# A change to a kernel

A Trainium2 kernel in raw Bass. Each change is traced through the code before it is run; then its result is given, and at the end why.

## The inputs

From the reference program:

~~~python
kernel_name = 'mk_prb_d1_jaxref_r4_4b6281'
~~~

The reference program's inputs, by name, type and shape:

~~~text
L0_attn_hidden_states: float32 [1, 2048, 512]
L0_attn_in_proj_w: float32 [2048, 512]
L0_attn_conv_w: float32 [1024, 4]
L0_attn_conv_b: float32 [1024]
L0_attn_x_proj_w: float32 [64, 1024]
L0_attn_dt_proj_w: float32 [1024, 32]
L0_attn_dt_proj_b: float32 [1024]
L0_attn_A: float32 [1024, 16]
L0_attn_D: float32 [1024]
L0_attn_out_proj_w: float32 [512, 1024]
L0_ffn_gate_w: float32 [64, 512]
L0_ffn_w_gate: float32 [64, 512, 352]
L0_ffn_w_up: float32 [64, 512, 352]
L0_ffn_w_down: float32 [64, 352, 512]
L0_ffn_sw_gate: float32 [512, 704]
L0_ffn_sw_up: float32 [512, 704]
L0_ffn_sw_down: float32 [704, 512]
~~~

## The kernel

This version passes the check below. Parts that the changes do not touch are left out, as marked.

~~~python
from contextlib import ExitStack
import concourse.bass as bass
from concourse import mybir
F32 = mybir.dt.float32
I32 = mybir.dt.int32
U32 = mybir.dt.uint32
ALU = mybir.AluOpType
ACT = mybir.ActivationFunctionType
AX = mybir.AxisListType.X
P = 128
T, H = 2048, 512
KH = H // P
CH = 512
NCH = T // CH
TJ = CH // P
DI, NS, RANK, TAPS = 1024, 16, 32, 4
ND = DI // P
STEPS = NCH * ND
E, TOPK, CAP, I = 64, 6, 64, 352
NP = E // 2
ISH = 704
NI = (ISH + P - 1) // P
ITAIL = ISH - (NI - 1) * P
IK = [(0, 128), (128, 128), (256, 96)]
XS = H + E
ROWS = T + CAP
# ... lines 27 to 33 stand in the diff
        def sb(name, shape, dt=F32):
            return ctx.enter_context(nc.sbuf_tensor(name, shape, dt))
        def ps(name, shape):
            return ctx.enter_context(nc.psum_tensor(name, shape, F32))
        def sem(name):
# ... lines 39 to 45 stand in the diff
        cb = sb("conv_b", [P, ND])
        stats = sb("ln_stats", [P, TJ, 6])
        mv = sb("ln_mean_var", [P, TJ, 2])
        vare = sb("ln_var_eps", [P, TJ])
        mhalf = sb("minus_half", [P, TJ])
        rstd = sb("ln_rstd", [P, TJ])
        xs = sb("xn_scores", [P, TJ, XS])
# ... lines 53 to 63 left out
        tioi = sb("token_rank_i", [P, NCH * TJ], I32)
        tio = sb("token_rank", [P, NCH * TJ])
# ... lines 66 to 70 left out
        V = sb("rank_T", [E, T])
        lst = sb("slot_rank", [E, CAP])
        lt1 = sb("slot_tmp1", [E, CAP])
        lt2 = sb("slot_tmp2", [E, CAP])
        lidx = sb("slot_token", [E, CAP])
        lid2 = sb("slot_token_pairs", [NP, 2 * CAP])
        xr = sb("conv_in", [P, ND, CH + TAPS - 1])
# ... lines 78 to 83 stand in the diff
        pS = ps("p_small", [P, CH])
        lg = pS[:, 0:TJ * E].rearrange("p (j e) -> p j e", j=TJ)
        pV = pS[0:E, :]
        pL_gather = pIn[0][:, 0:NP]
        pL_scatter = pIn[1][0:CAP, 0:E]
        s_x, s_w = sem("x_loaded"), sem("weights_loaded")
        s_const, s_ident = sem("constants_set"), sem("identity_set")
        s_var, s_rstd, s_xn = sem("var_ready"), sem("rstd_ready"), sem("xn_ready")
        s_xT, s_xnT = sem("xT_in_psum"), sem("xnT_ready")
        s_lps, s_lT, s_lg = sem("logitsT_in_psum"), sem("logitsT_ready"), sem("logits_in_psum")
        s_sh, s_ex, s_sc = sem("shift_ready"), sem("exp_ready"), sem("scores_ready")
        s_val, s_vps, s_V = sem("rank_ready"), sem("rankT_in_psum"), sem("rankT_ready")
# ... lines 96 to 133 stand in the diff
        @block.gpsimd
        def _(pool):
            pool.memset(zero[:, :], 0.0).then_inc(s_z, 1)
            pool.memset(ident[:, :], 0.0).then_inc(s_ident, 1)
# ... lines 138 to 142 left out
            pool.iota(tioi[:, :], [[-P, NCH * TJ]], base=T, channel_multiplier=-1).then_inc(s_const, 1)
            pool.iota(sioi[:, :], [[1, CAP]], base=0, channel_multiplier=0).then_inc(s_const, 1)
            pool.sem_inc(s_xns, 16)
            pool.sem_inc(s_xts, 16)
            pool.wait_ge(s_const, 1)
            with pool.Fori(0, NCH) as c:
# ... lines 149 to 151 left out
        def _(dve):
            dve.memset(xr[:, :, CH:CH + TAPS - 1], 0.0).then_inc(s_conv, ND)
# ... lines 154 to 157 left out
            PRE, PER = 3, TJ + TJ + 1 + 1 + 1 + TJ + TJ + 1 + TOPK + 1 + ND * (TAPS - 2)
            with dve.Fori(0, NCH) as c:
                done = [0]
                def chain(ins):
                    done[0] += 1
                    return ins.then_inc(s_dve, 1)
                def settled(apart=False):
                    dve.wait_ge(s_dve, PER * c + (PRE + done[0]))
                    if apart:
                        dve.sem_inc(s_past, 1)
                settled()
                dve.wait_ge(s_x, 32)
                for j in range(TJ):
                    chain(dve.bn_stats(stats[:, j, :], x[:, bass.ds(c * TJ + j, 1), :].rearrange("p a h -> p (a h)")))
# ... lines 172 to 181 left out
                def conv(d):
                    for k in range(TAPS - 1):
# ... lines 184 to 187 left out
                        ins = dve.scalar_tensor_tensor(acc[:, d % 2, :], xr[:, d, k:k + CH], cw[:, d, k:k + 1],
# ... lines 189 to 204 left out
                dve.sem_inc(s_past, 1)
                for j in range(TJ):
                    chain(dve.max(m8[:, j, :], xs[:, j, H:XS]))
                settled(apart=True)
                for j in range(TJ):
                    chain(dve.max_index(ix[:, j, :], m8[:, j, :], xs[:, j, H:XS]))
# ... lines 211 to 220 left out
                dve.tensor_tensor(val[:, :, :], chosen[:, :, :],
                                  tio[:, bass.ds(c * TJ, TJ)].unsqueeze(2).to_broadcast([P, TJ, E]), ALU.mult).then_inc(s_val, 1)
# ... lines 223 to 225 left out
            base, n = PRE + PER * NCH, 0
            dve.wait_ge(s_V, NCH)
# ... lines 228 to 237 left out
            dve.scalar_tensor_tensor(lt2[:, :], lst[:, :], 0.0, lt1[:, :], ALU.is_gt, ALU.mult).then_inc(s_dve, 1)
            dve.wait_ge(s_dve, base + n + 2)
            dve.scalar_tensor_tensor(lidx[:, :], sio[:, :], float(T), lt2[:, :], ALU.add, ALU.subtract).then_inc(s_dve, 1)
# ... lines 241 to 245 left out
            dve.tensor_copy(gidx[:, NP:], pL_gather[:, 0:1]).then_inc(s_idx, 1)
            dve.tensor_copy(sidx[:, 1:], pL_scatter).then_inc(s_idx, 1)
            dve.tensor_copy(sidx[:, 0:1], pL_scatter[:, 0:1]).then_inc(s_idx, 1)
# ... lines 249 to 255 stand in the diff
                act.wait_ge(s_xT, c + 1)
                act.activation(xnT[:, :, bass.ds(c * CH, CH)], pT[:, :, :], ACT.Copy).then_inc(s_xnT, 1)
                act.wait_ge(s_lps, c + 1)
                act.activation(lT[:, :], pL[:, :], ACT.Copy).then_inc(s_lT, 1)
                act.wait_ge(s_halo, c + 1)
# ... lines 261 to 272 stand in the diff
                act.activation(ex[:, :, :], sh[:, :, :], ACT.Exp).then_inc(s_ex, 1)
                for d in range(2, ND):
# ... lines 275 to 308 stand in the diff
                pe.sem_inc(s_past, 1)
# ... lines 310 to 317 stand in the diff
                    ins = pe.transpose(pV[:, j * P:(j + 1) * P], val[:, j, :], ident[:, :])
                ins.then_inc(s_vps, 1)
                for d in range(ND):
                    pe.wait_ge(s_xt, ND * c + (d + 1))
# ... lines 322 to 329 stand in the diff
def stage2(nc, io, keep):
    with ExitStack() as ctx:
        def sb(name, shape, dt=F32):
            return ctx.enter_context(nc.sbuf_tensor(name, shape, dt))
        def ps(name, shape):
            return ctx.enter_context(nc.psum_tensor(name, shape, F32))
        def sem(name):
            return ctx.enter_context(nc.semaphore(name))
        xnT, ident, gidx, sidx = keep["xnT"], keep["ident"], keep["gidx"], keep["sidx"]
        Bb = sb("B_bcast", [P, NS, CH])
        Cb = sb("C_bcast", [P, NS, CH])
# ... lines 341 to 350 stand in the diff
        zr, zl = sb("dt_relu", [P, CH]), sb("dt_ln", [P, CH])
        dt = sb("dt", [P, 2, CH])
# ... lines 353 to 359 stand in the diff
        xg = sb("tokens_of_pair", [P, 2, XS])
        xgT = sb("tokens_T", [P, KH, P])
        sg = sb("silu_g", [P, I])
        hh = sb("expert_h", [P, I])
        hT = sb("expert_h_T", [P, len(IK), P])
        yo = sb("expert_y", [P, 2, H])
        wsc = sb("score_of_slot", [P, STEPS + 2])
        gi = sb("gather_rows", [P, 2], I32)
        si = sb("scatter_rows", [CAP, 2, 2], I32)
        hps = ps("p_state", [P, 2, GS, CH])
        pY = ps("p_y", [P, CH])
        pG, pU = ps("p_g", [P, CH]), ps("p_u", [P, CH])
        pM = ps("p_misc", [P, CH])
        s_par = sem("params_loaded")
        s_tile = [sem(f"tile_loaded{u}") for u in range(2)]
        s_B = [sem(f"B_loaded{q}") for q in range(4)]
        s_C = [sem(f"C_loaded{q}") for q in range(4)]
        s_wg, s_wu, s_wd = sem("w_gate_loaded"), sem("w_up_loaded"), sem("w_down_loaded")
        s_xg = [sem(f"tokens_gathered{u}") for u in range(2)]
        s_yz = sem("zero_rows_set")
        s_gi, s_si = sem("gather_rows_set"), sem("scatter_rows_set")
        s_sa, s_sb = sem("scattered_a"), sem("scattered_b")
        s_dtps, s_zr, s_za, s_ze, s_zl, s_dt, s_dtx = (sem("dt_in_psum"), sem("dt_relu_ready"), sem("dt_abs_ready"), sem("dt_exp_ready"),
# ... lines 383 to 390 stand in the diff
        s_yd, s_g, s_gst, s_c0 = sem("y_skip_ready"), sem("gated_ready"), sem("gated_stored"), sem("carry_cleared")
        wg_v = io["w_gate"].rearrange("n a (p k) i -> n p a k i", k=KH)
        wu_v = io["w_up"].rearrange("n a (p k) i -> n p a k i", k=KH)
        block = ctx.enter_context(nc.Block())
        @block.sync
        def _(sp):
            sp.dma_start(A[:, :, :], io["A"]).then_inc(s_par, 16)
            sp.dma_start(Dp[:, :], io["D"]).then_inc(s_par, 16)
            sp.dma_start(dtb[:, :], io["dt_b"]).then_inc(s_par, 16)
            def load_tile(c, d):
                u = d % 2
# ... lines 402 to 408 stand in the diff
            load_tile(0, 0)
            sp.sem_inc(s_gst, 32)
            with sp.Fori(0, NCH) as c:
                for d in range(ND):
                    i = ND * c + d
                    if d == 0:
                        for q in range(4):
                            sp.wait_ge(s_dbx, NG * ND * c + 2 * (q + 1))
                            load_bc(Bb, 0, c, q, s_B)
                            sp.wait_ge(s_hc, NG * ND * c + 2 * (q + 1))
                            load_bc(Cb, NS, c, q, s_C)
                    for w, w_v, s_used, s_loaded in ((wg, wg_v, s_gps, s_wg), (wu, wu_v, s_ups, s_wu)):
                        sp.wait_ge(s_used, i + 1)
                        sp.dma_start(w[:, :, :, :], w_v[i]).then_inc(s_loaded, 16)
                    sp.wait_ge(s_g, i + 1)
                    sp.dma_start(io["g_d"][i], gb[:, 1 - d % 2, :]).then_inc(s_gst, 16)
                    load_tile(c, d + 1)
            sp.wait_ge(s_g, STEPS + 1)
            sp.dma_start(io["g_d"][STEPS], gb[:, 1, :]).then_inc(s_gst, 16)
            sp.wait_ge(s_gst, 16 * (STEPS + 3))
            sp.wait_ge(s_tile[0], 64 * (STEPS // 2 + 1))
        @block.gpsimd
        def _(pool):
            pool.sem_inc(s_dbx, NG)
            pool.memset(yo[:, :, :], 0.0).then_inc(s_yz, 1)
            pool.iota(si[:, :, :], [[0, 2], [0, 2]], base=T, channel_multiplier=1).then_inc(s_si, 1)
            pool.wait_ge(s_yz, 1)
            pool.dma_start(io["moe_a"][T:ROWS, :], yo[0:CAP, 0, :]).then_inc(s_sa, 16)
            pool.dma_start(io["moe_b"][T:ROWS, :], yo[0:CAP, 0, :]).then_inc(s_sb, 16)
            def gather(n, u):
                pool.tensor_copy(gi[:, u:u + 1], gidx[:, n:n + 1] if isinstance(n, int) else gidx[:, bass.ds(n, 1)]).then_inc(s_gi, 1)
                pool.wait_ge(s_gi, n + 1)
                pool.sem_inc(s_past, 1)
                pool.indirect_dma_start(xg[:, u, :], None, io["xn_d"],
                                        bass.IndirectOffsetOnAxis(ap=gi[:, u:u + 1].bitcast(U32), axis=0)).then_inc(s_xg[u], 16)
            def scatter(n, u, last=False):
                pool.wait_ge(s_yo, n + 1)
                pool.wait_ge(s_sa, 16 * n + 16)
                pool.wait_ge(s_sb, 16 * n + 16)
                if not last:
                    for a in range(2):
                        at = n + NP * a
                        col = sidx[:, at:at + 1] if isinstance(n, int) else sidx[:, bass.ds(at, 1)]
                        pool.tensor_copy(si[:, 1 - u, a:a + 1], col).then_inc(s_si, 1)
                pool.wait_ge(s_si, 2 * n + (1 if last else 3))
                pool.sem_inc(s_past, 1)
                for a, (acc, s_s) in enumerate(((io["moe_a"], s_sa), (io["moe_b"], s_sb))):
                    pool.indirect_dma_start(acc, bass.IndirectOffsetOnAxis(ap=si[:, u, a:a + 1].bitcast(U32), axis=0),
                                            yo[CAP * a:CAP * a + CAP, u, :], None, compute_op=ALU.add).then_inc(s_s, 16)
            gather(0, 0)
            with pool.Fori(0, NCH) as c:
                with pool.Fori(0, ND // 2) as j:
                    for u in range(2):
                        i = ND * c + (2 * j + u)
                        pool.wait_ge(s_dtx, i + 1)
                        for g in range(NG):
                            if g % 2 == 0:
                                pool.wait_ge(s_B[g // 2], 16 * c + 16)
                            pool.wait_ge(s_scan, NG * i + (g + 1))
                            pool.tensor_tensor(dbx[:, g % 2, :, :], dtx[:, u, :].unsqueeze(1).to_broadcast([P, GS, CH]),
                                               Bb[:, GS * g:GS * g + GS, :], ALU.mult).then_inc(s_dbx, 1)
                            if g == GATHER_AT:
                                pool.wait_ge(s_xT, i + 1)
                                gather(i + 1, 1 - u)
                            if g == SCATTER_AT:
                                scatter(i, u)
            scatter(STEPS, 0)
            scatter(STEPS + 1, 1, last=True)
            pool.wait_ge(s_sa, 16 * (STEPS + 3))
            pool.wait_ge(s_sb, 16 * (STEPS + 3))
        @block.vector
        def _(dve):
# ... lines 481 to 487 stand in the diff
            def next_dt(n, u, half):
                dve.wait_ge(s_zl, n + 1)
                dve.tensor_tensor(dt[:, u, :], zr[:, :], zl[:, :], ALU.add).then_inc(s_dt, 1)
                dve.wait_ge(s_dt, n + 2)
                dve.wait_ge(s_tile[u], 64 * half)
                dve.tensor_tensor(dtx[:, u, :], dt[:, u, :], xt[:, u, :], ALU.mult).then_inc(s_dtx, 1)
            def skip_and_gate(n, u, d):
# ... lines 495 to 503 stand in the diff
                    for u in range(2):
                        i = ND * c + (2 * j + u)
                        half = ND // 2 * c + (j + 1)
                        for g in range(NG):
                            dve.wait_ge(s_dA, NG * i + (g + 1))
                            dve.wait_ge(s_dbx, NG * i + (NG + g + 1))
                            for s in range(GS):
                                n = GS * g + s
                                ins = dve.tensor_tensor_scan(
                                    hps[:, g % 2, s, :], hps[:, g % 2, s, :], dbx[:, g % 2, s, :],
                                    carry[:, bass.ds(i, 1), n:n + 1].rearrange("p a b -> p (a b)"), ALU.mult, ALU.add)
                            ins.then_inc(s_scan, 1)
                            dve.wait_ge(s_scan, NG * i + (g + 3))
                            dve.wait_ge(s_sum, NG * i + max(g, 1))
                            if g % 2 == 0:
# ... lines 519 to 536 stand in the diff
                act.wait_ge(s_dtps, n + 1)
                act.wait_ge(s_dt, n + 1)
                b = dtb[:, d:d + 1] if isinstance(d, int) else dtb[:, bass.ds(d, 1)]
                act.activation(zr[:, :], pM[:, :], ACT.Relu, bias=b)
                act.activation(zl[:, :], pM[:, :], ACT.Abs, bias=b).then_inc(s_za, 1)
                act.wait_ge(s_za, n + 1)
                act.activation(zl[:, :], zl[:, :], ACT.Exp, scale=-1.0).then_inc(s_ze, 1)
                act.wait_ge(s_ze, n + 1)
                act.activation(zl[:, :], zl[:, :], ACT.Ln, bias=1.0).then_inc(s_zl, 1)
            def weight_outputs(n, u):
                col = wsc[:, n:n + 1] if isinstance(n, int) else wsc[:, bass.ds(n, 1)]
                act.wait_ge(s_yps, n + 1)
                act.wait_ge(s_sa, 16 * n + 16)
                act.wait_ge(s_sb, 16 * n + 16)
                act.activation(yo[:, u, :], pG[:, :], ACT.Copy, scale=col).then_inc(s_yo, 1)
            def load_wd(n):
                for m, (at, k) in enumerate(IK):
                    act.dma_start(wd[0:k, :, m, :], io["w_down"][n][:, at:at + k, :].rearrange("a p h -> p a h")).then_inc(s_wd, 16)
            def take_hT(n):
                act.wait_ge(s_hTps, n + 1)
                act.activation(hT[:, :, :].rearrange("p m s -> p (m s)"), pU[:, 0:len(IK) * P], ACT.Copy).then_inc(s_hT, 1)
            softplus(0, 0)
            act.wait_ge(s_c0, 9)
            with act.Fori(0, NCH) as c:
                with act.Fori(0, ND // 2) as j:
                    for u in range(2):
                        i = ND * c + (2 * j + u)
                        d = 2 * j + u
                        def save_carry(row, g):
                            act.activation(carry[:, bass.ds(row, 1), GS * g:GS * g + GS].rearrange("p a b -> p (a b)"),
                                           hps[:, g % 2, :, CH - 1], ACT.Copy).then_inc(s_cry, 1)
                        act.wait_ge(s_dt, i + 2)
                        for g in range(NG):
                            act.wait_ge(s_hc, NG * i + (NG + g - 1))
                            if g < 2:
                                save_carry(i + (ND - 1), g + NG - 2)
                            else:
                                save_carry(i + ND, g - 2)
                            act.wait_ge(s_cry, NG * i + (g + 1))
                            for s in range(GS):
# ... lines 577 to 601 stand in the diff
            weight_outputs(STEPS + 1, 1)
        @block.tensor
        def _(pe):
            for s_free in (s_gps, s_ups, s_hTps, s_yps):
                pe.sem_inc(s_free, 1)
            pe.sem_inc(s_sum, 2)
            def dt_proj(n, u, half):
                pe.wait_ge(s_tile[u], 64 * half)
                pe.matmul(pM[:, :], wdt[:, u, :], ts[:, u, :], start=True, stop=True).then_inc(s_dtps, 1)
            def tokens_T(n, u, half):
                pe.wait_ge(s_xg[u], 16 * half)
                xgk = xg[:, u, 0:H].rearrange("s (p k) -> s k p", k=KH)
                for k in range(KH):
                    ins = pe.transpose(pM[:, k * P:(k + 1) * P], xgk[:, k, :], ident[:, :])
                ins.then_inc(s_xTps, 1)
            def gate_or_up(n, pX, w, s_w, s_done):
                pe.wait_ge(s_w, 16 * n + 16)
                for k in range(KH):
                    for a in range(2):
                        r = slice(CAP * a, CAP * a + CAP)
                        ins = pe.matmul(pX[r, 0:I], xgT[:, k, r], w[:, a, k, :], start=k == 0, stop=k == KH - 1)
                ins.then_inc(s_done, 1)
            def down(n):
                pe.wait_ge(s_hT, n + 1)
                pe.wait_ge(s_wd, 16 * len(IK) * (n + 1))
                for m, (at, k) in enumerate(IK):
                    for a in range(2):
                        r = slice(CAP * a, CAP * a + CAP)
                        ins = pe.matmul(pG[r, :], hT[0:k, m, r], wd[0:k, a, m, :], start=m == 0, stop=m == len(IK) - 1)
                ins.then_inc(s_yps, 1)
            dt_proj(0, 0, 1)
            pe.wait_ge(s_za, 1)
            tokens_T(0, 0, 1)
            pe.wait_ge(s_c0, 9)
            with pe.Fori(0, NCH) as c:
                with pe.Fori(0, ND // 2) as j:
                    for u in range(2):
                        i = ND * c + (2 * j + u)
                        half = ND // 2 * c + (j + 1)
                        def sum_states(g):
                            pe.wait_ge(s_hc, NG * i + (NG + g + 1))
                            if g == 0:
                                pe.wait_ge(s_yd, i + 1)
                            for s in range(GS):
                                ins = pe.matmul(pY[:, :], ident[:, :], hc[:, g % 3, s, :], start=g + s == 0, stop=g == NG - 1 and s == GS - 1)
                            ins.then_inc(s_sum, 1)
                        sum_states(0)
                        pe.wait_ge(s_xT, i + 1)
# ... lines 650 to 677 stand in the diff
    with ExitStack() as ctx:
        def sb(name, shape, dt=F32):
            return ctx.enter_context(nc.sbuf_tensor(name, shape, dt))
        def ps(name, shape):
            return ctx.enter_context(nc.psum_tensor(name, shape, F32))
        def sem(name):
            return ctx.enter_context(nc.semaphore(name))
        xnT = keep["xnT"]
        swg, swu = sb("sw_gate", [P, KH, ISH]), sb("sw_up", [P, KH, ISH])
        swd = sb("sw_down", [P, NI, H])
        wo = sb("w_out", [P, ND, H])
        gc = sb("gated_chunk", [P, ND, CH])
        xc, ma, mb = sb("x_chunk", [P, TJ, H]), sb("moe_a_chunk", [P, TJ, H]), sb("moe_b_chunk", [P, TJ, H])
        sg = sb("shared_silu", [P, 2, CH])
        hs = sb("shared_h", [P, NI, CH])
        res = sb("out_tile", [P, 2, H])
        pG = [ps(f"p_shared_g{b}", [P, CH]) for b in range(2)]
        pU = [ps(f"p_shared_u{b}", [P, CH]) for b in range(2)]
        pO = [ps(f"p_out{b}", [P, H]) for b in range(2)]
        s_w, s_gc, s_xc = sem("weights3_loaded"), sem("gated_loaded"), sem("residuals_loaded")
        s_gu, s_sg, s_hs, s_o = sem("shared_gu_in_psum"), sem("shared_silu_ready"), sem("shared_h_ready"), sem("out_in_psum")
        s_past = sem("wait_passed3")
        s_p1, s_base, s_res, s_st = sem("residual_part"), sem("residual_ready"), sem("out_ready"), [sem(f"out_stored{b}") for b in range(2)]
        tok = "(c j p) h -> c p j h"
        x_v = io["x"].rearrange(tok, p=P, j=TJ)
        ma_v, mb_v = (io[m][0:T, :].rearrange(tok, p=P, j=TJ) for m in ("moe_a", "moe_b"))
        out_v = io["out"].rearrange("(c j p) h -> c j p h", p=P, j=TJ)
        g_v = io["g_d"][1:STEPS + 1].rearrange("(c d) p t -> c p d t", d=ND)
# ... lines 706 to 708 left out
        def _(sp):
            sp.dma_start(swg[:, :, :], io["sw_gate"].rearrange("(k p) i -> p k i", p=P)).then_inc(s_w, 16)
            sp.dma_start(swu[:, :, :], io["sw_up"].rearrange("(k p) i -> p k i", p=P)).then_inc(s_w, 16)
            sp.dma_start(swd[:, 0:NI - 1, :], io["sw_down"][0:(NI - 1) * P, :].rearrange("(m p) h -> p m h", p=P)).then_inc(s_w, 16)
            sp.dma_start(swd[0:ITAIL, NI - 1, :], io["sw_down"][(NI - 1) * P:ISH, :]).then_inc(s_w, 16)
            sp.dma_start(wo[:, :, :], io["w_out"]).then_inc(s_w, 16)
            for b in range(2):
                sp.sem_inc(s_st[b], 16)
            with sp.Fori(0, NCH) as c:
# ... lines 718 to 751 left out
        def _(act):
            with act.Fori(0, NCH) as c:
                for m, n in enumerate(rows):
                    act.wait_ge(s_gu, NI * c + (m + 1))
                    act.wait_ge(s_hs, NI * c + (m + 1))
                    act.activation(sg[0:n, m % 2, :], pG[m % 2][0:n, :], ACT.Silu).then_inc(s_sg, 1)
        @block.tensor
        def _(pe):
            pe.sem_inc(s_o, 1)
            pe.wait_ge(s_w, 80)
            with pe.Fori(0, NCH) as c:
                for m, n in enumerate(rows):
                    pe.wait_ge(s_hs, NI * c + (m + 1))
                    pe.sem_inc(s_past, 1)
                    for pX, w in ((pG, swg), (pU, swu)):
                        for k in range(KH):
                            ins = pe.matmul(pX[m % 2][0:n, :], w[:, k, m * P:m * P + n], xnT[:, k, bass.ds(c * CH, CH)],
                                            start=k == 0, stop=k == KH - 1)
                    ins.then_inc(s_gu, 1)
                pe.wait_ge(s_gc, 16 * c + 16)
                for j in range(TJ):
# ... lines 773 to 781 left out
                    for m, n in enumerate(rows):
                        ins = pe.matmul(pO[j % 2][:, :], hs[0:n, m, t], swd[0:n, m, :], start=False, stop=m == NI - 1)
                    ins.then_inc(s_o, 1)
def layer_kernel(nc, io):
    with ExitStack() as ctx:
        keep = {
            "xnT": ctx.enter_context(nc.sbuf_tensor("xn_T", [P, KH, T], F32)),
            "ident": ctx.enter_context(nc.sbuf_tensor("identity", [P, P], F32)),
            "gidx": ctx.enter_context(nc.sbuf_tensor("gather_lists", [P, NP + 1], I32)),
            "sidx": ctx.enter_context(nc.sbuf_tensor("scatter_lists", [CAP, E + 1], I32)),
        }
        with ExitStack() as first:
            keep["ssm"] = first.enter_context(nc.sbuf_tensor("x_proj_out", [E, T], F32))
# ... lines 795 to 797 left out
def kernel(**inputs):
    import numpy as np
    import concourse.bacc as bacc
    from concourse.bass_utils import run_bass_kernel_spmd
# ... lines 802 to 816 stand in the diff
        "w_dt": np.concatenate([wdt, wdt[:1]]),
        "dt_b": np.concatenate([dtb, dtb[:, :1]], axis=1),
        "A": tiled(v["A"]),
        "D": np.concatenate([col(v["D"])] * 2, axis=1),
        "w_out": tiled(v["out_proj_w"].T),
        "w_router": tiled(v["gate_w"].T),
        "w_gate": pairs(v["w_gate"]), "w_up": pairs(v["w_up"]),
        "w_down": np.concatenate([pairs(v["w_down"])[:1], pairs(v["w_down"])]),
        "sw_gate": v["sw_gate"], "sw_up": v["sw_up"], "sw_down": v["sw_down"],
    }
# ... lines 827 to 833 stand in the diff
    layer_kernel(nc, io)
    r = run_bass_kernel_spmd(nc, [{f"in_{k}": a for k, a in arrays.items()}], core_ids=[0])
    return r.results[0]["out"].reshape(1, T, H)
~~~

## The check

Each version is built for the chip and then run in the instruction-level simulator with its race detector on. The run must end, and the outputs must be finite and agree with the reference within bounds. A version can fail by a data race, a semaphore race, a deadlock, NaN or inf, wrong values, a read of memory that it has not written, or a refusal by the build. The simulator fills memory that was never written with NaN and refuses most reads of bytes that still belong to an earlier tile.

## Change 1, to the kernel above

~~~diff
--- before.py
+++ after.py
@@ -27,7 +27,9 @@
 GS = 2
 NG = NS // GS
 EPS = 1e-5
-GATHER_AT, SCATTER_AT = 1, 4
+GATHER_AT, SCATTER_AT = 1, 5
+SKIP_AT, NEXT_DT_AT, HH_AT = 1, 6, 7
+TOKENS_AT, WEIGHT_AT, SILU_AT, SOFTPLUS_AT = 1, 3, 5, 6
 assert NP == STEPS
 def stage1(nc, io, keep):
     with ExitStack() as ctx:
@@ -39,7 +41,7 @@
             return ctx.enter_context(nc.semaphore(name))
         xnT, ssm, ident, gidx, sidx = keep["xnT"], keep["ssm"], keep["ident"], keep["gidx"], keep["sidx"]
         x = sb("x_in", [P, NCH * TJ, H])
-        win = sb("w_in_x", [P, KH, DI])
+        win = sb("w_in", [P, KH, 2 * DI])
         wgate = sb("w_router", [P, KH, E])
         wxp = sb("w_x_proj", [P, ND, E])
         cw = sb("conv_w", [P, ND, TAPS])
@@ -78,6 +80,7 @@
         acc = sb("conv_acc", [P, 2, CH])
         xt = sb("conv_out", [P, ND, CH])
         zero = sb("zeros", [P, XS])
+        sz = sb("silu_gate", [P, 2, CH])
         pT = ps("p_xT", [P, KH, CH])
         pL = ps("p_logits_ssm", [E, CH])
         pIn = [ps(f"p_in{b}", [P, CH]) for b in range(2)]
@@ -96,38 +99,56 @@
         s_in, s_acc, s_conv, s_xt = sem("in_proj_in_psum"), sem("conv_first_tap"), sem("conv_done"), sem("conv_out_ready")
         s_sps, s_ssm = sem("ssm_in_psum"), sem("ssm_ready")
         s_xns, s_xts, s_bcs = sem("xn_stored"), sem("xt_stored"), sem("bc_stored")
+        s_win = sem("w_in_loaded")
+        s_zps, s_sz, s_szs = sem("gate_in_psum"), sem("silu_gate_ready"), [sem(f"silu_gate_stored{b}") for b in range(2)]
         s_z, s_zd = sem("zeros_set"), sem("zeros_stored")
         s_dve, s_halo = sem("vector_chain"), sem("halo_moved")
         s_past = sem("wait_passed")
         s_lid, s_lps2, s_idx = sem("lists_ready"), sem("lists_in_psum"), sem("lists_stored")
+        order = [("x", 0), ("x", 1)]
+        for d in range(2, ND):
+            order += [("x", d)] + ([("gate", d - 2)] if d - 2 < ND // 2 else [])
+        order += [("gate", d) for d in range(ND // 2, ND)]
+        bank = {tile: n % 2 for n, tile in enumerate(order)}
         xn_v = io["xn_d"][0:T, :].rearrange("(c j p) h -> c p j h", p=P, j=TJ)
         block = ctx.enter_context(nc.Block())
         @block.sync
         def _(sp):
             sp.dma_start(x[:, 0:TJ, :], io["x"][0:CH, :].rearrange("(j p) h -> p j h", p=P)).then_inc(s_x, 16)
-            sp.dma_start(win[:, :, :], io["w_in_x"]).then_inc(s_w, 16)
             sp.dma_start(wgate[:, :, :], io["w_router"]).then_inc(s_w, 16)
             sp.dma_start(wxp[:, :, :], io["w_x_proj"]).then_inc(s_w, 16)
             sp.dma_start(cw[:, :, :], io["conv_w"]).then_inc(s_w, 16)
             sp.dma_start(cb[:, :], io["conv_b"]).then_inc(s_w, 16)
             sp.wait_ge(s_x, 16)
+            sp.dma_start(win[:, :, :], io["w_in"]).then_inc(s_win, 16)
             sp.dma_start(x[:, TJ:, :], io["x"][CH:T, :].rearrange("(j p) h -> p j h", p=P)).then_inc(s_x, 16)
             sp.wait_ge(s_z, 1)
             sp.dma_start(io["xn_d"][T:ROWS, :], zero[0:CAP, :]).then_inc(s_zd, 16)
             sp.dma_start(io["xt_d"][STEPS], zero[:, 0:CH]).then_inc(s_zd, 16)
+            sp.dma_start(io["sz_d"][STEPS], zero[:, 0:CH]).then_inc(s_zd, 16)
             sp.dma_start(io["ts_d"][NCH], zero[0:RANK, 0:CH]).then_inc(s_zd, 16)
             with sp.Fori(0, T // P) as n:
                 sp.dma_start(io["moe_a"][bass.ds(n * P, P), :], zero[:, 0:H]).then_inc(s_zd, 16)
                 sp.dma_start(io["moe_b"][bass.ds(n * P, P), :], zero[:, 0:H]).then_inc(s_zd, 16)
+            for b in range(2):
+                sp.sem_inc(s_szs[b], 16)
             with sp.Fori(0, NCH) as c:
+                def store_gates(tiles):
+                    for d in tiles:
+                        sp.wait_ge(s_sz, ND * c + (ND + d + 1))
+                        sp.dma_start(io["sz_d"][ND * c + d], sz[:, d % 2, :]).then_inc(s_szs[d % 2], 16)
                 sp.wait_ge(s_sc, c + 1)
                 sp.dma_start(xn_v[c], xs[:, :, :]).then_inc(s_xns, 16)
+                store_gates(range(ND // 2))
                 sp.wait_ge(s_xt, ND * c + ND)
                 sp.dma_start(io["xt_d"][0:STEPS].rearrange("(c d) p t -> c p d t", d=ND)[c], xt[:, :, :]).then_inc(s_xts, 16)
                 sp.wait_ge(s_ssm, c + 1)
                 sp.dma_start(io["ts_d"][c], ssm[0:RANK, bass.ds(c * CH, CH)]).then_inc(s_bcs, 16)
                 sp.dma_start(io["bc_d"][:, bass.ds(c * CH, CH)], ssm[RANK:E, bass.ds(c * CH, CH)]).then_inc(s_bcs, 16)
-            sp.wait_ge(s_zd, 16 * (3 + 2 * T // P))
+                store_gates(range(ND // 2, ND))
+            for b in range(2):
+                sp.wait_ge(s_szs[b], 16 * (STEPS // 2 + 1))
+            sp.wait_ge(s_zd, 16 * (4 + 2 * T // P))
             sp.wait_ge(s_xns, 16 * (NCH + 1))
             sp.wait_ge(s_xts, 16 * (NCH + 1))
             sp.wait_ge(s_bcs, 32 * NCH)
@@ -249,7 +270,8 @@
             dve.wait_ge(s_idx, 4)
         @block.scalar
         def _(act):
-            act.wait_ge(s_w, 80)
+            act.wait_ge(s_w, 64)
+            act.sem_inc(s_sz, ND)
             with act.Fori(0, NCH) as c:
                 act.wait_ge(s_conv, ND * c + ND)
                 act.activation(xr[:, :, 0:TAPS - 1], xr[:, :, CH:CH + TAPS - 1], ACT.Copy).then_inc(s_halo, 1)
@@ -261,12 +283,16 @@
                 act.wait_ge(s_xts, 16 * c + 16)
                 def first_tap(d):
                     act.wait_ge(s_in, ND * c + d + 1)
-                    act.activation(xr[:, d, TAPS - 1:], pIn[d % 2][:, :], ACT.Copy)
-                    act.activation(acc[:, d % 2, :], pIn[d % 2][:, :], ACT.Identity, bias=cb[:, d:d + 1],
+                    act.activation(xr[:, d, TAPS - 1:], pIn[bank["x", d]][:, :], ACT.Copy)
+                    act.activation(acc[:, d % 2, :], pIn[bank["x", d]][:, :], ACT.Identity, bias=cb[:, d:d + 1],
                                    scale=cw[:, d, TAPS - 1:TAPS]).then_inc(s_acc, 1)
                 def silu(d):
                     act.wait_ge(s_conv, ND * c + (ND + d + 1))
                     act.activation(xt[:, d, :], acc[:, d % 2, :], ACT.Silu).then_inc(s_xt, 1)
+                def silu_gate(d):
+                    act.wait_ge(s_zps, ND * c + (d + 1))
+                    act.wait_ge(s_szs[d % 2], 8 * ND * c + 16 * (d // 2 + 1))
+                    act.activation(sz[:, d % 2, :], pIn[bank["gate", d]][:, :], ACT.Silu).then_inc(s_sz, 1)
                 first_tap(0)
                 first_tap(1)
                 act.wait_ge(s_sh, c + 1)
@@ -275,34 +301,44 @@
                     silu(d - 2)
                     act.wait_ge(s_xt, ND * c + (d - 1))
                     first_tap(d)
+                    if d - 2 < ND // 2:
+                        silu_gate(d - 2)
                 silu(ND - 2)
                 silu(ND - 1)
                 act.wait_ge(s_vps, c + 1)
                 act.activation(V[:, bass.ds(c * CH, CH)], pV, ACT.Copy).then_inc(s_V, 1)
                 act.wait_ge(s_sps, c + 1)
                 act.activation(ssm[:, bass.ds(c * CH, CH)], pL[:, :], ACT.Copy).then_inc(s_ssm, 1)
+                for d in range(ND // 2, ND):
+                    silu_gate(d)
         @block.tensor
         def _(pe):
             pe.wait_ge(s_ident, 2)
-            pe.wait_ge(s_w, 80)
             with pe.Fori(0, NCH) as c:
                 for j in range(TJ):
                     pe.wait_ge(s_xn, TJ * c + (j + 1))
                     for k in range(KH):
                         ins = pe.transpose(pT[:, k, j * P:(j + 1) * P], xs[:, j, k * P:(k + 1) * P], ident[:, :])
                 ins.then_inc(s_xT, 1)
+                pe.wait_ge(s_w, 64)
                 pe.wait_ge(s_xnT, c + 1)
                 pe.sem_inc(s_past, 1)
                 for k in range(KH):
                     ins = pe.matmul(pL[:, :], wgate[:, k, :], xnT[:, k, bass.ds(c * CH, CH)], start=k == 0, stop=k == KH - 1)
                 ins.then_inc(s_lps, 1)
-                def in_proj(d):
-                    if d >= 2:
-                        pe.wait_ge(s_acc, ND * c + (d - 1))
+                pe.wait_ge(s_win, 16)
+                def in_proj(d, half="x"):
+                    n = order.index((half, d))
+                    was, e = order[n - 2]
+                    if was == "gate":
+                        pe.wait_ge(s_sz, ND * c + (e + 1 if n < 2 else ND + e + 1))
+                    else:
+                        pe.wait_ge(s_acc, ND * c + (e + 1))
+                    at = d * P if half == "x" else DI + d * P
                     for k in range(KH):
-                        ins = pe.matmul(pIn[d % 2][:, :], win[:, k, d * P:(d + 1) * P], xnT[:, k, bass.ds(c * CH, CH)],
+                        ins = pe.matmul(pIn[n % 2][:, :], win[:, k, at:at + P], xnT[:, k, bass.ds(c * CH, CH)],
                                         start=k == 0, stop=k == KH - 1)
-                    ins.then_inc(s_in, 1)
+                    ins.then_inc(s_in if half == "x" else s_zps, 1)
                 in_proj(0)
                 in_proj(1)
                 pe.wait_ge(s_lT, c + 1)
@@ -310,8 +346,8 @@
                 for j in range(TJ):
                     ins = pe.transpose(lg[:, j, :], lT[:, j * P:(j + 1) * P], ident[0:E, 0:E])
                 ins.then_inc(s_lg, 1)
-                for d in range(2, ND):
-                    in_proj(d)
+                for half, d in order[2:-ND // 2]:
+                    in_proj(d, half)
                 pe.wait_ge(s_val, c + 1)
                 pe.sem_inc(s_past, 1)
                 for j in range(TJ):
@@ -322,8 +358,11 @@
                     pe.sem_inc(s_past, 1)
                     ins = pe.matmul(pL[:, :], wxp[:, d, :], xt[:, d, :], start=d == 0, stop=d == ND - 1)
                 ins.then_inc(s_sps, 1)
+                for d in range(ND // 2, ND):
+                    in_proj(d, "gate")
                 pe.wait_ge(s_V, c + 1)
                 pe.wait_ge(s_ssm, c + 1)
+            pe.wait_ge(s_sz, ND * (NCH + 1))
             pe.wait_ge(s_lid, 2)
             pe.transpose(pL_gather, lid2[:, :], ident[0:NP, 0:NP])
             pe.transpose(pL_scatter, lidx[:, :], ident[0:E, 0:E]).then_inc(s_lps2, 1)
@@ -341,10 +380,10 @@
         wg = sb("w_gate_pair", [P, 2, KH, I])
         wu = sb("w_up_pair", [P, 2, KH, I])
         wd = sb("w_down_pair", [P, 2, len(IK), H])
-        wz = sb("w_in_gate", [P, 2, KH, P])
         wdt = sb("w_dt", [RANK, 2, P])
         ts = sb("ts_tile", [RANK, 2, CH])
         xt = sb("xt_tile", [P, 2, CH])
+        sz = sb("silu_gate_tile", [P, 2, CH])
         A = sb("A_par", [P, ND, NS])
         Dp = sb("D_par", [P, 2 * ND])
         dtb = sb("dt_bias", [P, ND + 1])
@@ -353,7 +392,6 @@
         dtx = sb("dt_x", [P, 2, CH])
         dbx = sb("dB_x", [P, 2, GS, CH])
         hc = sb("h_times_C", [P, 3, GS, CH])
-        sz = sb("silu_gate", [P, CH])
         yd = sb("y_skip", [P, CH])
         gb = sb("y_gated", [P, 2, CH])
         carry = sb("state_carry", [P, ND + STEPS, NS])
@@ -383,8 +421,8 @@
                                                  sem("dt_ln_ready"), sem("dt_ready"), sem("dtx_ready"))
         s_dbx, s_dA, s_scan, s_hc, s_sum, s_cry = (sem("dbx_ready"), sem("dA_ready"), sem("scan_done"), sem("hc_ready"),
                                                    sem("hc_summed"), sem("carry_saved"))
-        s_xTps, s_xT, s_zps, s_sz, s_gps, s_ups, s_sg, s_hh, s_hTps, s_hT, s_yps, s_yo = (
-            sem("tokensT_in_psum"), sem("tokensT_ready"), sem("gate_in_psum"), sem("silu_gate_ready"),
+        s_xTps, s_xT, s_gps, s_ups, s_sg, s_hh, s_hTps, s_hT, s_yps, s_yo = (
+            sem("tokensT_in_psum"), sem("tokensT_ready"),
             sem("expert_g_in_psum"), sem("expert_u_in_psum"), sem("silu_g_ready"), sem("h_ready"), sem("hT_in_psum"), sem("hT_ready"),
             sem("expert_y_in_psum"), sem("expert_y_ready"))
         s_past = sem("wait_passed2")
@@ -402,7 +440,7 @@
                 sp.dma_start(wdt[:, u, :], io["w_dt"][d]).then_inc(s_tile[u], 16)
                 sp.dma_start(ts[:, u, :], io["ts_d"][c + d // ND]).then_inc(s_tile[u], 16)
                 sp.dma_start(xt[:, u, :], io["xt_d"][ND * c + d]).then_inc(s_tile[u], 16)
-                sp.dma_start(wz[:, u, :, :], io["w_in_g"][d]).then_inc(s_tile[u], 16)
+                sp.dma_start(sz[:, u, :], io["sz_d"][ND * c + d]).then_inc(s_tile[u], 16)
             def load_bc(dst, first, c, q, s_q):
                 rows = io["bc_d"][first + 4 * q:first + 4 * q + 4, bass.ds(c * CH, CH)]
                 sp.dma_start(dst[:, 4 * q:4 * q + 4, :], rows.unsqueeze(0).to_broadcast([P, 4, CH])).then_inc(s_q[q], 16)
@@ -481,7 +519,7 @@
             dve.sem_inc(s_scan, 2)
             dve.sem_inc(s_hc, NG)
             dve.sem_inc(s_dt, 1)
-            for t in (carry[:, :, :], hps[:, :, :, :], pY[:, :], pG[:, :], pU[:, :], hT[:, :, :], wsc[:, :], xt[:, 1, :], sz[:, :]):
+            for t in (carry[:, :, :], hps[:, :, :, :], pY[:, :], pG[:, :], pU[:, :], hT[:, :, :], wsc[:, :], xt[:, 1, :], sz[:, 1, :]):
                 dve.memset(t, 0.0).then_inc(s_c0, 1)
             dve.wait_ge(s_c0, 9)
             dve.wait_ge(s_par, 48)
@@ -495,9 +533,8 @@
                 dve.wait_ge(s_sum, NG * n + 2)
                 dve.scalar_tensor_tensor(yd[:, :], xt[:, u, :], Dp[:, d], pY[:, :], ALU.mult, ALU.add).then_inc(s_yd, 1)
                 dve.wait_ge(s_yd, n + 1)
-                dve.wait_ge(s_sz, n + 1)
                 dve.wait_ge(s_gst, 16 * n + 16)
-                dve.tensor_tensor(gb[:, u, :], yd[:, :], sz[:, :], ALU.mult).then_inc(s_g, 1)
+                dve.tensor_tensor(gb[:, u, :], yd[:, :], sz[:, u, :], ALU.mult).then_inc(s_g, 1)
             next_dt(0, 0, 1)
             with dve.Fori(0, NCH) as c:
                 with dve.Fori(0, ND // 2) as j:
@@ -519,18 +556,17 @@
                                 dve.wait_ge(s_C[g // 2], 16 * c + 16)
                             dve.tensor_tensor(hc[:, g % 3, :, :], hps[:, g % 2, :, :], Cb[:, GS * g:GS * g + GS, :],
                                               ALU.mult).then_inc(s_hc, 1)
-                            if g == 0:
+                            if g == SKIP_AT:
                                 skip_and_gate(i, 1 - u, bass.ds(2 * j + (u + ND - 1), 1))
-                            if g == 6:
+                            if g == HH_AT:
                                 dve.wait_ge(s_sg, i + 1)
                                 dve.wait_ge(s_ups, i + 2)
                                 dve.tensor_tensor(hh[:, :], sg[:, :], pU[:, 0:I], ALU.mult).then_inc(s_hh, 1)
-                            if g == 4:
+                            if g == NEXT_DT_AT:
                                 next_dt(i + 1, 1 - u, half + u)
             skip_and_gate(STEPS, 1, bass.ds(2 * ND - 1, 1))
         @block.scalar
         def _(act):
-            act.sem_inc(s_sz, 1)
             act.preload_act_table_set("natural_log_exp_and_others")
             act.wait_ge(s_par, 48)
             def softplus(n, d):
@@ -577,25 +613,22 @@
                                 ins = act.activation(hps[:, g % 2, s, :], dt[:, u, :], ACT.Exp,
                                                      scale=A[:, bass.ds(d, 1), GS * g + s:GS * g + s + 1].rearrange("p a b -> p (a b)"))
                             ins.then_inc(s_dA, 1)
-                            if g == 1:
+                            if g == TOKENS_AT:
                                 act.wait_ge(s_xTps, i + 1)
                                 for a in range(2):
                                     r = slice(CAP * a, CAP * a + CAP)
                                     act.activation(wsc[r, bass.ds(i + 2, 1)], xg[r, u, bass.ds(i + (H + NP * a), 1)], ACT.Copy)
                                 act.activation(xgT[:, :, :].rearrange("p k s -> p (k s)"), pM[:, :], ACT.Copy).then_inc(s_xT, 1)
-                            if g == 2:
+                            if g == WEIGHT_AT:
                                 weight_outputs(i, u)
                                 take_hT(i)
                                 load_wd(i)
-                            if g == 3:
-                                softplus(i + 1, d + 1)
-                            if g == 5:
-                                act.wait_ge(s_zps, i + 1)
-                                act.wait_ge(s_g, i + 1)
-                                act.activation(sz[:, :], pM[:, :], ACT.Silu).then_inc(s_sz, 1)
+                            if g == SILU_AT:
                                 act.wait_ge(s_gps, i + 2)
                                 act.activation(sg[:, :], pG[:, 0:I], ACT.Silu).then_inc(s_sg, 1)
                                 act.preload_act_table_set("natural_log_exp_and_others")
+                            if g == SOFTPLUS_AT:
+                                softplus(i + 1, d + 1)
             weight_outputs(STEPS, 0)
             take_hT(STEPS)
             load_wd(STEPS)
@@ -650,28 +683,23 @@
                         pe.wait_ge(s_yo, i + 1)
                         gate_or_up(i, pG, wg, s_wg, s_gps)
                         sum_states(1)
+                        sum_states(2)
                         dt_proj(i + 1, 1 - u, half + u)
-                        sum_states(2)
+                        sum_states(3)
                         pe.wait_ge(s_hT, i + 1)
                         gate_or_up(i, pU, wu, s_wu, s_ups)
-                        sum_states(3)
+                        sum_states(4)
+                        sum_states(5)
                         pe.wait_ge(s_za, i + 2)
-                        for k in range(KH):
-                            ins = pe.matmul(pM[:, :], wz[:, u, k, :], xnT[:, k, bass.ds(c * CH, CH)], start=k == 0, stop=k == KH - 1)
-                            if k == 1:
-                                sum_states(4)
-                        ins.then_inc(s_zps, 1)
-                        sum_states(5)
+                        tokens_T(i + 1, 1 - u, half + u)
                         sum_states(6)
                         sum_states(7)
+                        pe.wait_ge(s_sg, i + 1)
+                        down(i)
                         pe.wait_ge(s_hh, i + 1)
                         for m, (at, n) in enumerate(IK):
                             ins = pe.transpose(pU[0:n, m * P:(m + 1) * P], hh[:, at:at + n], ident[:, :])
                         ins.then_inc(s_hTps, 1)
-                        pe.wait_ge(s_sz, i + 2)
-                        tokens_T(i + 1, 1 - u, half + u)
-                        pe.wait_ge(s_sg, i + 1)
-                        down(i)
             pe.wait_ge(s_yo, STEPS + 1)
             down(STEPS)
 def stage3(nc, io, keep):
@@ -802,15 +830,13 @@
     v = {k.split("_", 2)[2]: np.asarray(a) for k, a in inputs.items()}
     tiled = lambda a: np.ascontiguousarray(a.reshape(-1, P, a.shape[-1]).transpose(1, 0, 2))
     wi = v["in_proj_w"]
-    wz = np.stack([tiled(wi[DI + d * P:DI + (d + 1) * P].T) for d in range(ND)])
     wdt = np.ascontiguousarray(v["dt_proj_w"].T.reshape(RANK, ND, P).transpose(1, 0, 2))
     col = lambda a: np.ascontiguousarray(a.reshape(ND, P).T)
     dtb = col(v["dt_proj_b"])
     pairs = lambda a: np.stack([a[:NP], a[NP:]], axis=1)
     arrays = {
         "x": v["hidden_states"].reshape(T, H),
-        "w_in_x": tiled(wi[:DI].T),
-        "w_in_g": np.concatenate([wz, wz[:1]]),
+        "w_in": tiled(wi.T),
         "conv_w": tiled(v["conv_w"]),
         "conv_b": col(v["conv_b"]),
         "w_x_proj": tiled(v["x_proj_w"].T),
@@ -827,7 +853,7 @@
     arrays = {k: np.ascontiguousarray(a) for k, a in arrays.items()}
     nc = bacc.Bacc("TRN2", target_bir_lowering=False, num_devices=1)
     io = {k: nc.dram_tensor(f"in_{k}", a.shape, F32, kind="ExternalInput").ap() for k, a in arrays.items()}
-    for name, shape in (("xn_d", (ROWS, XS)), ("moe_a", (ROWS, H)), ("moe_b", (ROWS, H)), ("xt_d", (STEPS + 1, P, CH)),
+    for name, shape in (("xn_d", (ROWS, XS)), ("moe_a", (ROWS, H)), ("moe_b", (ROWS, H)), ("xt_d", (STEPS + 1, P, CH)), ("sz_d", (STEPS + 1, P, CH)),
                         ("g_d", (STEPS + 1, P, CH)), ("bc_d", (2 * NS, T)), ("ts_d", (NCH + 1, RANK, CH))):
         io[name] = nc.dram_tensor(name, shape, F32, kind="Internal").ap()
     io["out"] = nc.dram_tensor("out", (T, H), F32, kind="ExternalOutput").ap()
~~~

### Trace

1. The hunks in order.
   - Constants: `SCATTER_AT` 4→5; new `SKIP_AT, NEXT_DT_AT, HH_AT = 1, 6, 7` (old 0, 4, 6) and `TOKENS_AT, WEIGHT_AT, SILU_AT, SOFTPLUS_AT = 1, 3, 5, 6`.
   - Stage 1 buffers: `win` doubles; new `sz` [P,2,CH]; new `s_win`, `s_zps`, `s_sz`, `s_szs[2]`; `order`/`bank` over `pIn`.
   - Stage 1 sync: `win` on `s_win`; `sz_d` zero row and gate stores; `s_zd` total 4.
   - Stage 1 scalar: `s_w` 64, `silu_gate`. Tensor: `in_proj(d, half)`, gate matmuls, `s_sz` wait before the list transposes.
   - Stage 2: `wz` gone, `sz` becomes a loaded tile; `s_zps`, `s_sz` gone; vector, scalar and tensor slots move; `down` goes before the `hh` transposes.
   - Host: `w_in`, `sz_d`.

2. Stage 1 banks. `order` = x0 x1 x2 g0 x3 g1 x4 g2 x5 g3 x6 x7 g4 g5 g6 g7, 16 entries. The slice `order[2:-ND // 2]` is `[2:-4]`, n = 2 to 11, and the last four gates come later, so each tile runs once. The wait for `order[n-2]`: n=0 takes g6, `s_sz >= 8c+7`; n=1 takes g7, 8c+8. With the initial 8, gate e of chunk c-1 gives 8+8(c-1)+e+1 = 8c+e+1. At c=0 the initial 8 passes both. n=5 waits for g0, `s_sz >= 8c+9`, exact. n=11 (x7) waits for g3, 8c+12, exact. n=12 waits for x6, `s_acc >= 8c+7`. The scalar engine reads `pIn[bank[...]]`, the same parity. Closed.

3. Stage 1 stores. `silu_gate(d)` waits `s_szs[d%2] >= 64c + 16(d//2+1)`. d=0, c=0: 16, from `sem_inc`. d=2: 32, after gate 0 is stored. c=1, d=0: 80 = 16+64. The end is 16*17 = 272 = 16 + 16 stores of 16. Only one store per buffer is in flight, because gate d+2 is not written before store d is complete. That avoids the shared-semaphore fault the Trainium skill's DMA page warns of. `s_zd`: 4 + 32 stores, matches.

4. Can `silu_gate(2)` hang? It needs gate 0 stored, and the sync queue first waits `s_sc >= c+1`. Where the vector engine places convolutions 2 to 7 relative to the scores is in lines left out. The printed `PER` sum lists `ND * (TAPS - 2)` last, so no cycle is shown. Through `s_acc` the scalar engine's `s_w >= 64` already orders the vector engine's reads of `cw`.

5. List transposes into `pIn[0]`, `pIn[1]`: the last readers are gates 6 and 7. `pe.wait_ge(s_sz, ND * (NCH + 1))` is 40 = 8+32. Closed.
   Space: `win` +16384 and `sz` +4096 bytes. The printed tensors make about 173 KiB at most; the few small omitted ones do not reach 208. Stage 2 shrinks by 2048.

6. Stage 2 `sz` tile. `load_tile(c, d+1)` writes `sz[:, 1-u]` after `s_g >= i+1`, which is the multiply that read `sz[:, 1-u]` for tile i-1. The read is covered by `s_tile[u]` in `next_dt`. The first skip reads `sz[:, 1, :]`, which the memset fills; the list still has 9 entries. The row at ND*c+8 ≤ 32 exists and row 32 is zero. Closed.

7. `pM`. Tokens of i are copied at g=1 (`s_xT` i+1); `dt_proj(i+1)` follows that wait. `softplus(i+1)` at g=6 raises `s_za` to i+2, and `tokens_T(i+1)` waits for it. The FIFO scalar queue runs Relu before Abs, so both reads are done. `pG`: `down(i)` waits `s_sg >= i+1`. `pU`: the transposes wait `s_hh >= i+1`; the next gate product waits `s_hT`. `wd`: `load_wd(i)` follows `s_yps >= i+1`, hence `down(i-1)`. Closed.

8. Cycle test, tile i. The tensor queue holds sum 1 until `s_yo >= i+1`, from the scalar engine at g=3. The vector engine at g=4 needs `s_sum >= 8i+4`, sum 1. The scalar engine's g=3 needs `s_hc >= 8i+10`, that is g=1 done, so it proceeds. `s_za` at g=6 needs g=4 done and `dt_proj(i+1)`; the tensor queue has then at most sum 3, the up product, sum 4 and sum 5 to finish ahead of its `s_za` wait. The vector `next_dt` at g=6 comes after that softplus. No cycle.

9. `hc` slots. The vector engine writes `hc[:, g % 3, :, :]` after `dve.wait_ge(s_sum, NG * i + max(g, 1))`, which the diff leaves as it was. `s_sum` starts at 2, so sum g of tile i brings it to 8i+3+g.
   - g=0, slot 0: last reader is sum 6 of tile i-1, count 8(i-1)+9 = 8i+1. Wait 8i+1, exact.
   - g=1, slot 1: last reader is sum 7 of tile i-1 (7%3=1), count 8i+2. Wait is `max(1,1)`, 8i+1: one short.
   - g=2, slot 2: reader sum 5, count 8i. Wait 8i+2, enough.
   - g=3, slot 0: sum 0 of tile i, 8i+3, exact.
   So g=1 needs another line.

10. What supplied it before? `skip_and_gate` has `dve.wait_ge(s_sum, NG * n + 2)`, with n=i. At `if g == 0` it ran after the g=0 product and before the g=1 write. Now `if g == SKIP_AT` with 1 stands after the `hc` product of g=1, so the write precedes the wait.

11. Does anything else order sum 7 of tile i-1 before that write? Take i=1. Sum 7 of tile 0 reads `hc[:, 1]`; the vector engine writes `hc[:, 1]` at g=1 of tile 1.
   - `s_dA >= 8i+2`: the scalar engine last heard from the tensor queue at softplus (`s_dtps`, before sum 3) and at silu (`s_gps`). Its g=1 token wait, `s_xTps`, comes after the `s_dA` increment, and those transposes precede sum 6.
   - `s_dbx`: the gpsimd gather, with its `s_xT` wait, follows the g=1 product; before it are only `s_dtx`, `s_B`, `s_scan`.
   - `hh` at g=7 of tile 0 waits `s_sg`, which follows `s_gps`, and `s_ups`; `s_gps` and `s_ups` are both raised before sum 4 in the tensor queue.
   - `s_C` comes from the sync queue, whose waits reach nothing after sum 7.
   None covers sum 7. In time the tensor engine may well be done, but no wait makes it so.

12. Weighing. Stage 1 closes on its printed lines. In stage 2 the unordered pair exists on every tile from i=1: a tensor-engine read of `hc[:, 1]` and a vector-engine overwrite, with a wait one increment short. No deadlock or earlier fault was found, and values would probably be right by timing. The forecast is that the race detector reports a data race on `h_times_C` in SBUF.

Verdict before the run: it fails with a data race (chance of passing: 5 in 100).

### Result

The version failed with a data race.

~~~text
RaceCondition: Single-core race (core 0)
WRITE(h_times_C) without proper synchronization with prior op READ(h_times_C) which is PE instruction #443, but this WRITE is only synchronized with PE instructions through #442.
Prior Instruction I-2667 :  PE Matmult wait:S[hc_ready]>=R[PE_tmp_2664] out=[dt.float32@p_y_set:[[512, 128], [1, 512]]] in=[dt.float32@h_times_C_set+1024:[[3072, 128], [1, 512]], dt.float32@identity_set:[[128, 128], [1, 128]]] start_tensor_calc=False stop_tensor_calc=False tile_size=(128, 128) tile_position=(0, 0) 
Current Instruction I-1727 : DVE TensorTensor wait:S[hc_summed]>=R[DVE_tmp_1677] out=[dt.float32@h_times_C_set+1024:[[3072, 128], [1, 1024]]] in=[dt.float32@p_state_set+1024:[[2048, 128], [1, 1024]], dt.float32@C_bcast_set+1024:[[8192, 128], [1, 1024]]] op=AluOpType.mult  update:S[hc_ready]++1
~~~

## Trying a fix

Steps 9 to 11 found this. `h_times_C_set+1024` is slot 1; the READ, PE #443, is the first matmul of sum 7; the WRITE, I-1727, is covered only through #442, sum 6. A repair can make the g=1 product wait for NG * i + 2.

~~~diff
--- before.py
+++ after.py
@@ -552,5 +552,5 @@
                             ins.then_inc(s_scan, 1)
                             dve.wait_ge(s_scan, NG * i + (g + 3))
-                            dve.wait_ge(s_sum, NG * i + max(g, 1))
+                            dve.wait_ge(s_sum, NG * i + min(g + 1, max(g, 2)))
                             if g % 2 == 0:
                                 dve.wait_ge(s_C[g // 2], 16 * c + 16)
~~~

The added amounts become 1, 2, 2, 3 and so on up to 7: only g=1 changes, and it now covers sum 7 of the previous tile. At i=0 the initial 2 meets it. Sum 7 needs only work of the earlier tile and the gathered tokens, so no cycle appears. Slots for `pM`, `pG`, `pU` and `sz` recount cleanly. The remaining risk is a second ordering fault that this one hid. Chance of passing: 91 in 100.

The patched version passed the check.

The pass confirms that the g=1 wait closes the race; it was not run on a chip. It cures the fault and gives up no part of the change. The wait need not stand at g=1: the same count in the g=0 wait, earlier in the same queue, would also cover the g=1 write. "only work of the earlier tile and the gathered tokens" is false: `dt_proj`, queued before sum 7, also waits for the next tile's load on `s_tile`.

## Why change 1 failed

The deciding rule, from the Trainium skill's architecture page, is that engines run in parallel and only a semaphore orders them; unsynchronized access to the same memory is a real hazard. Before the change, the wait inside `skip_and_gate` supplied the missing count ahead of the g=1 write. A chip is therefore exposed too. Whether its timing would let sum 7 read overwritten values was not tried.

The trace in hindsight. The forecast was right. Steps 9 and 10 decided it: "8i+1: one short" at g=1, and the skip's wait moved behind the write. Step 11 ruled out the other routes. Step 7 misnames one wait: the product that waits on `s_hT` is the up product, which writes `pU`, not the gate product.

Step 4 leaned on left-out lines for a possible hang. The patched version leaves those stage 1 lines as they were and ran to its end, so the simulator met no hang there or in the cycle of step 8. Step 5's space total omits unprinted tensors, but the version was built. Step 12's "values would probably be right by timing" is a guess, not run.

To carry over. When a block that contains a semaphore wait moves to a later slot of an engine's loop, recount every access it used to precede, because its wait may have been the only thing ordering that access after another engine's, as with this rotating buffer's last reader from the previous tile.
